# A change to a kernel

A Trainium2 kernel in raw Bass. Each change is traced through the code before it is run; then its result is given, and at the end why.

## The inputs

From the reference program:

~~~python
kernel_name = 'mk_cond_resid_d2_seqx_r2_a4591e'
_drawn_inputs = setup_inputs
def setup_inputs(seed: int=0):
    np.random.seed(seed)
    _w = jnp.asarray
    def _rec_inputs():
        import jax
        import jax.numpy as jnp
        _rk = jax.random.key(seed)
        x = -7.109e-05 + 0.9999 * jax.random.normal(jax.random.fold_in(_rk, 1), (8, 512, 2048), jnp.float32)
        _lenS = 512 - jax.random.randint(jax.random.fold_in(_rk, 7), (8,), 0, max(1, 512 // 4) + 1, jnp.int32)
        _lenS2 = 512 - jax.random.randint(jax.random.fold_in(_rk, 8), (8,), 0, max(1, 512 // 4) + 1, jnp.int32)
        itok_B_0_15 = jax.random.randint(jax.random.fold_in(_rk, 11), (8,), 0, 16, jnp.int32)
        itok_B_9_3973 = jax.random.randint(jax.random.fold_in(_rk, 12), (8,), 9, 1987, jnp.int32)
        return (x, itok_B_0_15, itok_B_9_3973)
    x, itok_B_0_15, itok_B_9_3973 = _rec_inputs()
    def _L0_cond_setup():
        import jax, jax.numpy as jnp
        import numpy as np
        MAX_LORAS = 16
        IN, OUT = (2048, 2048)
        B, S = (8, 1024)
        key = jax.random.key(seed)
        k1, k2, k3 = jax.random.split(key, 3)
        x = jax.random.normal(k1, (B, S, IN), dtype=jnp.float32)
        adapter_ids = jax.random.randint(k2, (B,), 0, MAX_LORAS)
        weight = jax.random.normal(k3, (MAX_LORAS, OUT, IN), dtype=jnp.float32) * 0.02
        return {'x': x, 'adapter_ids': adapter_ids, 'weight': weight}
    _L0_cond_all = _L0_cond_setup()
    _L0_cond_in = {k: v for k, v in _L0_cond_all.items() if k in ('weight',)}
    del _L0_cond_all
    def _L1_cond_setup():
        import jax, jax.numpy as jnp
        import numpy as np
        from jax import lax
        B, E, T = (32, 256, 2048)
        K = 5
        PAD = (K - 1) // 2
        key = jax.random.key(seed)
        k1, k2, k3 = jax.random.split(key, 3)
        x = jax.random.normal(k1, (B, E, T), dtype=jnp.float32)
        length = jax.random.randint(k2, (B,), 1, T + 1, dtype=jnp.int64)
        conv_w = jax.random.normal(k3, (1, 1, K), dtype=jnp.float32) * (1.0 / np.sqrt(K))
        return {'x': x, 'length': length, 'conv_w': conv_w}
    _L1_cond_all = _L1_cond_setup()
    _L1_cond_in = {k: v for k, v in _L1_cond_all.items() if k in ('conv_w',)}
    del _L1_cond_all
    return {'x': x, 'itok_B_0_15': itok_B_0_15, 'itok_B_9_3973': itok_B_9_3973, 'L0_cond_weight': _L0_cond_in['weight'], 'L1_cond_conv_w': _L1_cond_in['conv_w']}
def setup_inputs(seed=0):
    import zlib
    import numpy as np
    out = dict(_drawn_inputs(seed))
    spreads = {}
    factors = {'L1_cond_conv_w': 4.09}
    for name, (base, spread) in spreads.items():
        noise = np.random.default_rng([zlib.crc32(name.encode()), seed]).standard_normal(out[name].shape)
        drawn = base * np.exp(spread * noise) if base else spread * noise
        out[name] = jnp.asarray(drawn.astype(out[name].dtype))
    for name, factor in factors.items():
        out[name] = (out[name] * factor).astype(out[name].dtype)
    return out
~~~

## The kernel

This version passes the check below. Parts that the changes do not touch are left out, as marked.

~~~python
from contextlib import ExitStack
import concourse.bass as bass
from concourse import mybir
ALU = mybir.AluOpType
ACT = mybir.ActivationFunctionType
AX_X = mybir.AxisListType.X
F32 = mybir.dt.float32
F32R = mybir.dt.float32r
BF16 = mybir.dt.bfloat16
I32 = mybir.dt.int32
P = 128
BLK = 32
QUADS = P // BLK
ROWS = 512
HALF = 256
ORDER = [("C", 0, 0), ("C", 0, 1), ("C", 0, 2), ("C", 0, 3), ("P", 2, 0), ("P", 2, 1),
# ... lines 17 to 28 stand in the diff
X_HI = [("u", 0), ("u", 1), ("u", 2), ("u", 3), ("P", 2), ("P", 1), ("P", 4), ("P", 5), ("P", 6), ("P", 3), ("P", 7)]
X_LO_POOL = [("P", 2), ("P", 1), ("P", 4)]
X_LO_DVE = [("u", 0), ("u", 1), ("u", 2), ("u", 3), ("P", 5), ("P", 6), ("P", 3), ("P", 7)]
S_ORDER = [S1, S3, S2, S4]
S_NAMES = ["S1", "S3", "S2", "S4"]
def lora_gate_program(nc, x, adapter_ids, lengths, weight, conv_w, out):
    B, S, D = x.shape
    ADAPTERS, OUT_DIM, _ = weight.shape
    TAPS = conv_w.shape[-1]
    PAD = (TAPS - 1) // 2
    assert S == ROWS and OUT_DIM == D and D == 4 * ROWS
    CHUNKS = OUT_DIM // ROWS
    ST = S // P
    PAIRS = CHUNKS // 2
    N = B * PAIRS
    PAIR_COLS = 2 * ROWS
    ZS = 4
    RAWS = 6
    LOAD_INC = 16 * QUADS
# ... lines 48 to 83 stand in the diff
        return len(X_LO_POOL) * b + X_LO_POOL.index(what) + 1
    def x_los_dve(b, what):
        return len(X_LO_DVE) * b + X_LO_DVE.index(what) + 1
    def sums_made(b, name):
        return len(S_NAMES) * b + S_NAMES.index(name) + 1
    T_ORDER = [(1, 0), (1, 1), (2, 0), (2, 1), (3, 0), (3, 1), (4, 0), (4, 1)]
    def ts_made(n, r, v):
        return len(T_ORDER) * n + T_ORDER.index((r, v)) + 1
    def row_sums(b):
        return 12 * (b + 1)
    with ExitStack() as ctx:
        def sb(name, shape, dt=F32):
            return ctx.enter_context(nc.sbuf_tensor(name, shape, dt))
        def sem(name):
            return ctx.enter_context(nc.semaphore(name))
        with nc.sbuf_tensor("xs32", [P, 14, 4, HALF], F32) as xs32:
# ... lines 100 to 103 left out
        ring_hi = sb("ring_hi", [P, RING, 2 * ROWS], F32R)
        ring_lo = sb("ring_lo", [P, RING, 2 * ROWS], F32R)
        wblk = sb("wblk", [P, 4, 4, ROWS])
        wcl = sb("wcl", [P, 8, ROWS])
        raw = [sb(f"raw{i}", [P, ZS, HALF]) for i in range(RAWS)]
# ... lines 109 to 126 left out
        psum = ctx.enter_context(nc.psum_tensor("psum", [P, 4, 2, ROWS], F32))
# ... lines 128 to 131 left out
        raw_loaded = [sem(f"raw_loaded{i}") for i in range(RAWS)]
        turned = sem("turned")
        t_made = sem("t_made")
        s_made = sem("s_made")
        hi_ready = sem("hi_ready")
        lo_pool = sem("lo_pool")
# ... lines 138 to 141 left out
        unit_used = sem("unit_used")
        acc_read = sem("acc_read")
        residual_loaded = [[sem(f"residual_loaded{p}{h}") for h in range(2)] for p in range(PAIRS)]
# ... lines 145 to 152 left out
        stored = [[sem(f"stored{p}{h}") for h in range(2)] for p in range(PAIRS)]
# ... lines 154 to 159 left out
            return area32(u)
        def chunk_cols(n, c):
            m = PAIRS * (n % PAIRS) + c
            return slice(m * ROWS, (m + 1) * ROWS)
# ... lines 164 to 173 stand in the diff
            def load(name, source):
                s = PIECE[name]
# ... lines 176 to 183 stand in the diff
                load(("w", n, c, g, z), w_v[bass.ds(adapter, 1), PAIRS * (n % PAIRS) + c, z, g])
            def load_residual(b, p):
                if b == 0 and p == 1:
                    sp.wait_ge(setup_steps, SETUP_STEPS)
                for h in (1, 0):
                    if b > 0:
                        sp.wait_ge(stored[p][h], b * 16)
                    sp.dma_start(x1[:, 2 * h:2 * h + 2, p * PAIR_COLS:(p + 1) * PAIR_COLS],
                                 res_v[bass.ds(b, 1), p, h].rearrange("n p t j -> (n p) t j")
# ... lines 193 to 212 stand in the diff
                    load_residual(b, 0)
                if p == PAIRS - 1 and n + 1 < N:
                    for g in (1, 0):
                        for z in range(ZS):
                            load_x(b + 1, g, z)
                    adapter = adapter_of(b + 1)
# ... lines 219 to 228 left out
            for p in range(PAIRS):
                for h in range(2):
                    sp.wait_ge(stored[p][h], B * 16)
        @block.vector
        def _(dve):
# ... lines 234 to 238 left out
            def prepare_lengths():
# ... lines 240 to 257 left out
            def prepare_band():
                term = x1[:, 1, PAIR_COLS:PAIR_COLS + 3 * P].rearrange("p (n m) -> p n m", n=3)
                distance = x1[:, 0, PAIR_COLS:PAIR_COLS + 3 * P].rearrange("p (n m) -> p n m", n=3)
                dve.wait_ge(iota_ready, 2)
                chain(nc.vector.tensor_scalar(band[:, :, :], distance, 0.0, taps[:, 0:1],
                                              ALU.is_equal, ALU.mult))
                for j in range(1, TAPS):
                    chain(nc.vector.tensor_scalar(term, distance, float(j), taps[:, j:j + 1],
                                                  ALU.is_equal, ALU.mult))
                    chain(nc.vector.tensor_tensor(band[:, :, :], band[:, :, :], term, ALU.add))
            def turn(name, to):
# ... lines 269 to 297 stand in the diff
                if b > 0:
                    dve.wait_ge(unit_used, used(PAIRS * b - 1, ("P", 6, 1) if z >= ZS // 2 else ("P", 5, 1)))
                rows = slice(z % 2 * P, (z % 2 + 1) * P)
                at = A21 if z >= ZS // 2 else A11
                turn(("x", b, 0, z), xs32[:, at:at + 2].rearrange("p a j r -> p (a j) r")[:, :, rows])
            def lo_plain_x(b, u):
                dve.wait_ge(x_hi_ready, x_his(b, ("u", u)))
                ks = slice(2 * u, 2 * u + 2)
                nc.vector.tensor_tensor(xc_lo[:, ks, :].rearrange("p k r -> p (k r)"), x_staged(u),
                                        xc_hi[:, ks, :].rearrange("p k r -> p (k r)").bitcast(F32),
                                        ALU.subtract).then_inc(x_lo_dve, 1)
            def lo_x(b, r, source):
                hi, lo = AREA[r]
                dve.wait_ge(x_hi_ready, x_his(b, ("P", r)))
                nc.vector.tensor_tensor(area(lo), area32(source), area(hi).bitcast(F32),
                                        ALU.subtract).then_inc(x_lo_dve, 1)
            def lo_x5(b):
                dve.wait_ge(x_lo_pool, x_los_pool(b, ("P", 2)))
                dve.wait_ge(s_made, sums_made(b, "S4"))
                lo_x(b, 5, S1)
            def sum_x(b, name, a, c, op):
                to = S_ORDER[S_NAMES.index(name)]
                nc.vector.tensor_tensor(area32(to), area32(a), area32(c), op).then_inc(s_made, 1)
            def make_s1(b):
                if b > 0:
                    dve.wait_ge(unit_used, used(PAIRS * b - 1, ("P", 3, 1)))
                dve.wait_ge(turned, turns("x", b, 0, ZS - 1))
                sum_x(b, "S1", A21, A22, ALU.add)
            def make_s32(b):
                if b > 0:
                    dve.wait_ge(unit_used, used(PAIRS * b - 1, ("P", 7, 1)))
                sum_x(b, "S3", A11, A21, ALU.subtract)
                dve.wait_ge(s_made, sums_made(b, "S3"))
                sum_x(b, "S2", S1, A11, ALU.subtract)
            def make_s4(b):
                dve.wait_ge(s_made, sums_made(b, "S2"))
                sum_x(b, "S4", A12, S2, ALU.subtract)
# ... lines 335 to 341 stand in the diff
                nc.vector.tensor_tensor(wblk_half(to, v), wblk_half(a, v), wblk_half(c, v),
                                        ALU.subtract).then_inc(t_made, 1)
            def make_t1(n, v):
                dve.wait_ge(turned, turns("w", n, 1, 0, ZS - 1))
                dve.wait_ge(lo_dve, dve_los(n, ("P", 1, v)))
                make_t(n, 1, v)
            def make_t2(n, v):
                dve.wait_ge(lo_dve, dve_los(n, ("P", 5, v)))
                make_t(n, 2, v)
            def make_t3(n, v):
                dve.wait_ge(t_made, ts_made(n, 1, v))
                make_t(n, 3, v)
            def make_t4(n, v):
                dve.wait_ge(lo_pool, pool_los(n, ("P", 3, v)))
                dve.wait_ge(t_made, ts_made(n, 3, v))
                make_t(n, 4, v)
            def add(n, name, acc, h, c, after=None):
                p = n % PAIRS
                dve.wait_ge(residual_loaded[p][h], (n // PAIRS + 1) * 16)
                if after is not None:
                    dve.wait_ge(acc_read, reads(n, after))
                part_of = x1[:, 2 * h:2 * h + 2, chunk_cols(n, c)]
                nc.vector.tensor_tensor(part_of, psum[:, acc], part_of, ALU.add).then_inc(acc_read, 1)
            def add_cl21(n):
                dve.wait_ge(unit_used, used(n, ("C", 0, 3)))
# ... lines 367 to 391 stand in the diff
            def masked_sums(b, tiles, after):
                n = PAIRS * b + PAIRS - 1
                first = dve.value_load(start_i[0:1, b:b + 1], min_val=0, max_val=D - ROWS)
                dve.wait_ge(acc_read, reads(n, after))
                for t in tiles:
# ... lines 397 to 399 left out
                    nc.vector.scalar_tensor_tensor(
# ... lines 401 to 403 left out
                        accum_out=part[:, t, CHUNKS - 1:CHUNKS]).then_inc(masked_summed, 1)
            def row_means(b):
                dve.wait_ge(row_summed, row_sums(b))
                dve.wait_ge(masked_summed, ST * (b + 1))
# ... lines 408 to 411 left out
                nc.vector.tensor_reduce(mean[:, 1:ST + 1], weighed[:, :, :], AX_X, ALU.add).then_inc(mean_ready, 1)
            def finish_pair(n):
                add_b21(n)
                if n % PAIRS == PAIRS - 1:
# ... lines 416 to 462 stand in the diff
                add_e1(n)
                if p == 0:
                    lo_x(b, 6, S2)
                make_t3(n, 0)
                make_t3(n, 1)
                add_g11(n)
                if p == 0:
                    lo_x(b, 3, S4)
                    lo_x(b, 7, S3)
                if ahead:
                    for z in range(ZS):
                        turn_plain_x(b + 1, z)
# ... lines 475 to 482 stand in the diff
                make_t4(n, 0)
                make_t4(n, 1)
                if ahead:
                    lo_plain_x(b + 1, 0)
                    lo_plain_x(b + 1, 1)
                    make_s1(b + 1)
                if n + 1 < N:
                    turn_blocks(n + 1, 0)
                add_s3(n)
                if n + 1 < N:
# ... lines 493 to 500 stand in the diff
                    lo_plain_x(b + 1, 2)
            finish_pair(N - 1)
            assert step[0] == SETUP_STEPS
        @block.scalar
        def _(act):
            def load_head(name, source):
                s = PIECE[name]
# ... lines 508 to 520 stand in the diff
                elif u[1] == 3:
# ... lines 522 to 532 stand in the diff
                nc.scalar.copy(area(AREA[r][0]), area32(source)).then_inc(x_hi_ready, 1)
            def round_x2(b):
                act.wait_ge(x_lo_dve, x_los_dve(b, ("u", 0)))
                act.wait_ge(turned, turns("x", b, 0, ZS - 1))
                round_x(2, A12)
            def round_x1(b):
                act.wait_ge(x_lo_dve, x_los_dve(b, ("u", 2)))
                round_x(1, A11)
            def round_x4(b):
                if b > 0:
                    act.wait_ge(unit_used, used(PAIRS * b - 1, ("P", 4, 1)))
                round_x(4, A22)
            def round_x5(b):
                act.wait_ge(s_made, sums_made(b, "S2"))
                act.wait_ge(x_lo_pool, x_los_pool(b, ("P", 1)))
                round_x(5, S1)
            def round_x6(b):
                act.wait_ge(x_lo_pool, x_los_pool(b, ("P", 4)))
                act.wait_ge(s_made, sums_made(b, "S2"))
                round_x(6, S2)
            def round_x3(b):
                act.wait_ge(s_made, sums_made(b, "S4"))
                act.wait_ge(x_lo_dve, x_los_dve(b, ("P", 5)))
                round_x(3, S4)
            def round_x7(b):
                act.wait_ge(s_made, sums_made(b, "S3"))
                round_x(7, S3)
            summed = [0]
            def row_sum(n, c, h, after):
                m = PAIRS * (n % PAIRS) + c
                if m == CHUNKS - 1:
                    return
                act.wait_ge(acc_read, reads(n, after))
                for t in range(2 * h, 2 * h + 2):
                    if summed[0] > 0:
                        act.wait_ge(row_summed, summed[0])
                    nc.scalar.activation(junk[:, 1, :], x1[:, t, chunk_cols(n, c)], ACT.Copy,
                                         accum_out=part[:, t, m:m + 1]).then_inc(row_summed, 1)
                    summed[0] += 1
            def open_gate(b):
                act.wait_ge(conv_ready, b + 1)
                nc.scalar.activation(gate[:, :], psum[:, EPS, 0, 0:ST], ACT.Sigmoid).then_inc(gate_read, 1)
                act.wait_ge(gate_read, b + 1)
                nc.scalar.add(gate1[:, :], gate[:, :], 1.0).then_inc(gate_ready, 1)
# ... lines 577 to 580 left out
                nc.scalar.mul(x1[:, t, cols], x1[:, t, cols], gate1[:, t:t + 1]).then_inc(scaled, 1)
                scalings[0] += 1
            def store(b, p, h):
# ... lines 584 to 621 stand in the diff
                if p == 0:
                    round_x1(b)
                if closing:
# ... lines 625 to 634 left out
                if closing:
                    scale(0, 1)
                    store(b - 1, 0, 0)
                if closing:
# ... lines 639 to 646 stand in the diff
                    scale(1, 2)
                round_w(n, ("C", 1, 0))
                if closing:
# ... lines 650 to 686 left out
        def _(pool):
            distance = x1[:, 0, PAIR_COLS:PAIR_COLS + 3 * P].rearrange("p (n m) -> p n m", n=3)
            for n, shift in enumerate((0, -P, P)):
                last = nc.gpsimd.iota(distance[:, n, :], pattern=[[-1, P]], base=shift + PAD,
                                      channel_multiplier=1, allow_small_or_imprecise_dtypes=True)
            last.then_inc(iota_ready, 1)
            nc.gpsimd.iota(column[:, :], pattern=[[1, ROWS]], base=0, channel_multiplier=0,
                           allow_small_or_imprecise_dtypes=True).then_inc(iota_ready, 1)
            def lo_w(n, u):
                g = unit(n, u)
# ... lines 697 to 703 stand in the diff
                hi, lo = AREA[r]
                pool.wait_ge(x_hi_ready, x_his(b, ("P", r)))
                nc.gpsimd.tensor_tensor(area(lo), area32(source), area(hi).bitcast(F32),
                                        ALU.subtract).then_inc(x_lo_pool, 1)
            for n in range(N):
# ... lines 709 to 714 stand in the diff
                lo_w(n, ("P", 2, 0))
                if p == 0:
                    pool.wait_ge(x_lo_dve, x_los_dve(b, ("u", 3)))
                    lo_x(b, 1, A11)
# ... lines 719 to 734 left out
        def _(pe):
            def wait_lo(n, u):
                if u in ON_DVE:
# ... lines 738 to 748 stand in the diff
                        nc.tensor.matmul(acc, xc_hi[:, 2 * w + k, rows], hi, start=first(t) and k == 0, stop=False,
                                         skip_group_check=True)
                        nc.tensor.matmul(acc, xc_lo[:, 2 * w + k, rows], hi, start=False, stop=False,
# ... lines 752 to 758 stand in the diff
                                              start=False, stop=last and k == 1, skip_group_check=True)
                return mm
            def chunk_unit(n, c, w):
                u = ("C", c, w)
                pe.wait_ge(hi_ready, unit(n, u) + 1)
                if n % PAIRS == 0 and c == 0:
                    pe.wait_ge(x_lo_dve, x_los_dve(n // PAIRS, ("u", w)))
                return u
            def product(n, r, acc, first):
                b = n // PAIRS
                hi, lo = AREA[r]
                for v in range(2):
                    u = ("P", r, v)
                    g = unit(n, u)
                    pe.wait_ge(hi_ready, g + 1)
# ... lines 774 to 793 left out
                    mm.then_inc(unit_used, 1)
            def convolve(b):
                acc = psum[:, EPS, 0, 0:ST]
                pe.wait_ge(mean_ready, b + 1)
                pe.wait_ge(acc_read, reads(PAIRS * b + PAIRS - 1, "e12"))
# ... lines 799 to 816 stand in the diff
                product(n, 5, EPS, True)
                u = chunk_unit(n, 1, 0)
                pe.wait_ge(acc_read, reads(n, "cl21"))
                plain(n, u, (2, 3), lambda t: True, False)
                pe.wait_ge(acc_read, reads(n, "e1"))
                plain(n, u, (0, 1), lambda t: False, False).then_inc(unit_used, 1)
                pe.wait_ge(acc_read, reads(n, "s1"))
                product(n, 6, BETA, False)
                u = chunk_unit(n, 1, 1)
                plain(n, u, (2, 3, 0, 1), lambda t: False, False).then_inc(unit_used, 1)
                product(n, 3, EPS, False)
                pe.wait_ge(acc_read, reads(n, "s2"))
                product(n, 7, BETA, False)
                for w in (2, 3):
                    u = chunk_unit(n, 1, w)
                    plain(n, u, (2, 3, 0, 1), lambda t: False, w == 3).then_inc(unit_used, 1)
                pe.wait_ge(acc_read, reads(n, "s3"))
# ... lines 834 to 853 left out
~~~

## The check

Each version is built for the chip and then run in the instruction-level simulator with its race detector on. The run must end, and the outputs must be finite and agree with the reference within bounds. A version can fail by a data race, a semaphore race, a deadlock, NaN or inf, wrong values, a read of memory that it has not written, or a refusal by the build. The simulator fills memory that was never written with NaN and refuses most reads of bytes that still belong to an earlier tile.

## Change 1, to the kernel above

~~~diff
--- before.py
+++ after.py
@@ -17,12 +17,15 @@
          ("P", 1, 0), ("P", 1, 1), ("P", 5, 0), ("P", 5, 1), ("C", 1, 0), ("P", 6, 0), ("P", 6, 1),
          ("C", 1, 1), ("P", 3, 0), ("P", 3, 1), ("P", 7, 0), ("P", 7, 1), ("C", 1, 2), ("C", 1, 3),
          ("P", 4, 0), ("P", 4, 1)]
+ORDER_FIRST = [("C", c, u) for c in range(2) for u in range(4)] + [("P", r, v) for r in (2, 1, 5, 6, 3, 7, 4) for v in range(2)]
 UNITS = len(ORDER)
 UNIT = {u: i for i, u in enumerate(ORDER)}
+UNIT_FIRST = {u: i for i, u in enumerate(ORDER_FIRST)}
 RING = 3
 ON_DVE = [("P", 1, 0), ("P", 1, 1), ("P", 5, 0), ("P", 5, 1)]
 BETA, CL, GAMMA, EPS = range(4)
 READS = ["cl21", "s1", "e1", "g11", "s2", "s3", "e12", "cl22", "b21"]
+READS_FIRST = ["cl22", "cl21", "g11", "s1", "e1", "e12a", "s2", "e12", "s3", "b21"]
 AREA = {2: (0, 1), 1: (2, 3), 5: (4, 5), 6: (7, 6), 3: (8, 9), 7: (10, 11), 4: (12, 13)}
 A11, A12, A21, A22 = 4, 5, 6, 7
 S1, S2, S3, S4 = 8, 6, 11, 9
@@ -48,36 +51,43 @@
     SETUP_STEPS = 12 + 2 * (CHUNKS - 1) + 1 + 2 * (TAPS - 1)
     x_v = x.rearrange("n (z c b) (q g i) -> n z g q b c i", z=ZS, b=BLK, q=QUADS, g=2)
     w_v = weight.rearrange("a (m z c b) (q g i) -> a m z g q b c i", m=CHUNKS, z=ZS, b=BLK, q=QUADS, g=2)
+    x_first = x.rearrange("n (c b) (q g i) -> n g q b c i", b=BLK, q=QUADS, g=2)
+    w_first = weight.rearrange("a (m c b) (q g i) -> a m g q b c i", m=CHUNKS, b=BLK, q=QUADS, g=2)
     res_v = x.rearrange("n (h t p) (r j) -> n r h p t j", h=2, p=P, r=PAIRS)
     out_v = out.rearrange("n (h t p) (r j) -> n r h p t j", h=2, p=P, r=PAIRS)
-    pieces = []
-    for z in range(ZS):
-        pieces += [("x", 0, 1, z), ("w", 0, 0, 1, z)]
+    pieces = [("x first", 0), ("w first", 0), ("x first", 1), ("w first", 1),
+              ("x next", 0), ("x next", 1), ("w next", 0), ("w next", 1)]
+    pieces += [("w", 0, 1, 1, z) for z in range(ZS)]
     pieces += [("x", 0, 0, z) for z in range(ZS)] + [("w", 0, 0, 0, z) for z in range(ZS)]
+    pieces += [("w", 0, 1, 0, z) for z in range(ZS)]
     for n in range(N):
-        pieces += [("w", n, 1, 0, z) for z in range(ZS)]
-        pieces += [("w", n, 1, 1, z) for z in range(ZS)]
+        if n > 0:
+            pieces += [("w", n, 1, 0, z) for z in range(ZS)]
+            pieces += [("w", n, 1, 1, z) for z in range(ZS)]
         if n + 1 < N:
             if n % PAIRS == PAIRS - 1:
                 pieces += [("x", n // PAIRS + 1, 1, z) for z in range(ZS)]
                 pieces += [("x", n // PAIRS + 1, 0, z) for z in range(ZS)]
             pieces += [("w", n + 1, 0, 0, z) for z in range(ZS)]
             pieces += [("w", n + 1, 0, 1, z) for z in range(ZS)]
-    HEAD = 14
+    HEAD = 12
     PIECE = {name: s for s, name in enumerate(pieces)}
     def turns(*name):
         return PIECE[name] + 1
     def unit(n, u):
-        return UNITS * n + UNIT[u]
+        return UNITS * n + UNIT[u] if n > 0 else UNIT_FIRST[u]
     def used(n, u):
         return unit(n, u) + 1
     def dve_los(n, u):
         return len(ON_DVE) * n + ON_DVE.index(u) + 1
     def pool_los(n, u):
-        before = sum(v not in ON_DVE for v in ORDER[:UNIT[u] + 1])
+        order = ORDER if n > 0 else ORDER_FIRST
+        before = sum(v not in ON_DVE for v in order[:order.index(u) + 1])
         return (UNITS - len(ON_DVE)) * n + before
     def reads(n, name):
-        return len(READS) * n + READS.index(name) + 1
+        if n == 0:
+            return READS_FIRST.index(name) + 1
+        return len(READS_FIRST) + len(READS) * (n - 1) + READS.index(name) + 1
     def x_his(b, what):
         return len(X_HI) * b + X_HI.index(what) + 1
     def x_los_pool(b, what):
@@ -164,10 +174,23 @@
         def wblk_half(slot, v):
             return wblk[:, slot, 2 * v:2 * v + 2, :].rearrange("p j o -> p (j o)")
         SLOT_OF = {2: 1, 1: 0, 5: 0, 6: 0, 3: 3, 7: 2, 4: 3}
-        def unit_source(u):
+        def unit_source(n, u):
+            if n == 0 and u[:2] == ("C", 1):
+                return wblk_half(2 + u[2] // 2, u[2] % 2)
             if u[0] == "C":
                 return wcl[:, 2 * u[2]:2 * u[2] + 2, :].rearrange("p k o -> p (k o)")
             return wblk_half(SLOT_OF[u[1]], u[2])
+        def raw_part(s, q, source):
+            runs = source.shape[-1]
+            return raw[s % RAWS][BLK * q:BLK * (q + 1)].rearrange("p c i -> p (c i)").rearrange("p (c i) -> p c i", i=runs)
+        def first_x(u):
+            return x_first[bass.ds(0, 1), 1][:, :, :, :, u * 2 * BLK:(u + 1) * 2 * BLK]
+        def first_w(u, adapter):
+            return w_first[bass.ds(adapter, 1), 0, 1][:, :, :, :, u * 2 * BLK:(u + 1) * 2 * BLK]
+        def next_x(h):
+            return x_first[bass.ds(0, 1), 1][:, :, :, 8 * h:8 * (h + 1), 4 * BLK:8 * BLK]
+        def next_w(h, adapter):
+            return w_first[bass.ds(adapter, 1), 0, 1][:, :, :, 8 * h:8 * (h + 1), 4 * BLK:8 * BLK]
         @block.sync
         def _(sp):
             sp.dma_start(ids[:, :], adapter_ids.rearrange("(a n) -> a n", a=1)).then_inc(ids_loaded, 16)
@@ -176,8 +199,8 @@
                 if s >= RAWS:
                     sp.wait_ge(turned, s - RAWS + 1)
                 for q in range(QUADS // 2 if s < HEAD else QUADS):
-                    sp.dma_start(raw[s % RAWS][BLK * q:BLK * (q + 1)],
-                                 source[:, q].rearrange("n b c i -> (n b) c i")).then_inc(raw_loaded[s % RAWS], 16)
+                    sp.dma_start(raw_part(s, q, source), source[:, q].rearrange("n b c i -> (n b) c i")
+                                 ).then_inc(raw_loaded[s % RAWS], 16)
             def load_x(b, g, z):
                 load(("x", b, g, z), x_v[bass.ds(b, 1), z, g])
             def load_w(n, c, g, z, adapter):
@@ -193,20 +216,25 @@
                                  ).then_inc(residual_loaded[p][h], 16)
             def adapter_of(b):
                 return sp.value_load(ids[0:1, b:b + 1], min_val=0, max_val=ADAPTERS - 1)
-            load_x(0, 1, 0)
+            load(("x first", 0), first_x(0))
             sp.wait_ge(ids_loaded, 16)
             adapter = adapter_of(0)
-            load_w(0, 0, 1, 0, adapter)
-            for z in range(1, ZS):
-                load_x(0, 1, z)
-                load_w(0, 0, 1, z, adapter)
+            load(("w first", 0), first_w(0, adapter))
+            load(("x first", 1), first_x(1))
+            load(("w first", 1), first_w(1, adapter))
+            for h in range(2):
+                load(("x next", h), next_x(h))
+            for h in range(2):
+                load(("w next", h), next_w(h, adapter))
+            for z in range(ZS):
+                load_w(0, 1, 1, z, adapter)
             for z in range(ZS):
                 load_x(0, 0, z)
             for z in range(ZS):
                 load_w(0, 0, 0, z, adapter)
             for n in range(N):
                 b, p = n // PAIRS, n % PAIRS
-                for g in range(2):
+                for g in range(2 if n > 0 else 1):
                     for z in range(ZS):
                         load_w(n, 1, g, z, adapter)
                 if p == 0:
@@ -269,29 +297,27 @@
                 s = PIECE[name]
                 dve.wait_ge(raw_loaded[s % RAWS], LOAD_INC * (s // RAWS + 1))
                 nc.vector.transpose(to.rearrange("p t (c b) -> p t c b", b=BLK),
-                                    raw[s % RAWS][:, :, :].rearrange("p c (t i) -> p t c i", i=BLK)
+                                    raw[s % RAWS][:, :, :].rearrange("p c i -> p (c i)").rearrange(
+                                        "p (c t i) -> p t c i", t=to.shape[1], i=BLK)
                                     ).then_inc(turned, 1)
             def turn_blocks(n, c):
-                if n > 0 or c == 1:
-                    if c == 0:
-                        dve.wait_ge(lo_pool, pool_los(n - 1, ("P", 6, 1)))
-                    elif n > 0:
-                        dve.wait_ge(lo_pool, pool_los(n - 1, ("P", 4, 1)))
-                    if n > 0:
-                        dve.wait_ge(t_made, ts_made(n - 1, 4, 1))
+                if n > 0:
+                    dve.wait_ge(lo_pool, pool_los(n - 1, ("P", 4, 1) if c == 1 else ("P", 6, 1)))
+                    dve.wait_ge(t_made, ts_made(n - 1, 4, 1))
+                elif c == 1:
+                    dve.wait_ge(lo_pool, pool_los(0, ("C", 1, 3)))
                 for z in range(ZS):
                     turn(("w", n, c, 0, z),
                          wblk[:, 2 * c:2 * c + 2].rearrange("p s j o -> p (s j) o")[:, :, z * P:(z + 1) * P])
             def turn_plain(n, c):
                 if c == 1:
                     dve.wait_ge(lo_pool, pool_los(n, ("C", 0, 3)))
-                elif n > 0:
-                    dve.wait_ge(lo_pool, pool_los(n - 1, ("C", 1, 3)))
+                else:
+                    dve.wait_ge(lo_pool, pool_los(n - 1, ("C", 1 if n > 1 else 0, 3)))
                 for z in range(ZS):
                     turn(("w", n, c, 1, z), wcl[:, :, z * P:(z + 1) * P])
             def turn_plain_x(b, z):
-                if b > 0:
-                    dve.wait_ge(unit_used, used(PAIRS * b - 1, ("P", 1, 1)))
+                dve.wait_ge(unit_used, used(PAIRS * b - 1, ("P", 1, 1)))
                 turn(("x", b, 1, z), xs32[:, 0:4].rearrange("p a j r -> p (a j r)").rearrange(
                     "p (k r) -> p k r", r=ROWS)[:, :, z * P:(z + 1) * P])
             def turn_block_x(b, z):
@@ -335,7 +361,7 @@
             def lo_w(n, u):
                 g = unit(n, u)
                 dve.wait_ge(hi_ready, g + 1)
-                nc.vector.tensor_tensor(ring_lo[:, g % RING, :], unit_source(u),
+                nc.vector.tensor_tensor(ring_lo[:, g % RING, :], unit_source(n, u),
                                         ring_hi[:, g % RING, :].bitcast(F32), ALU.subtract).then_inc(lo_dve, 1)
             def make_t(n, r, v):
                 to, a, c = {1: (0, 2, 0), 2: (0, 3, 0), 3: (2, 3, 2), 4: (3, 1, 0)}[r]
@@ -367,25 +393,28 @@
                 add(n, "cl21", CL, 1, 0)
             def add_g11(n):
                 dve.wait_ge(unit_used, used(n, ("P", 2, 1)))
-                add(n, "g11", GAMMA, 0, 0, "s1")
+                add(n, "g11", GAMMA, 0, 0, "s1" if n > 0 else None)
             def add_s1(n):
                 dve.wait_ge(unit_used, used(n, ("P", 1, 1)))
-                add(n, "s1", BETA, 0, 0)
+                add(n, "s1", BETA, 0, 0, "g11" if n == 0 else None)
             def add_e1(n):
                 dve.wait_ge(unit_used, used(n, ("P", 5, 1)))
-                add(n, "e1", EPS, 1, 1)
+                add(n, "e1", EPS if n > 0 else GAMMA, 1, 1, "cl22" if n == 0 else None)
+            def add_e12a():
+                dve.wait_ge(unit_used, used(0, ("P", 5, 1)))
+                add(0, "e12a", GAMMA, 0, 1)
             def add_s2(n):
                 dve.wait_ge(unit_used, used(n, ("P", 6, 1)))
-                add(n, "s2", BETA, 0, 1)
+                add(n, "s2", BETA, 0, 1, "e12a" if n == 0 else None)
             def add_s3(n):
                 dve.wait_ge(unit_used, used(n, ("P", 7, 1)))
                 add(n, "s3", BETA, 1, 1, "e1")
             def add_e12(n):
-                dve.wait_ge(unit_used, used(n, ("C", 1, 3)))
+                dve.wait_ge(unit_used, used(n, ("C", 1, 3) if n > 0 else ("P", 3, 1)))
                 add(n, "e12", EPS, 0, 1, "s2")
             def add_cl22(n):
                 dve.wait_ge(unit_used, used(n, ("C", 1, 3)))
-                add(n, "cl22", CL, 1, 1, "s3")
+                add(n, "cl22", CL if n > 0 else BETA, 1, 1, "s3" if n > 0 else None)
             def add_b21(n):
                 dve.wait_ge(unit_used, used(n, ("P", 4, 1)))
                 add(n, "b21", BETA, 1, 0, "cl21")
@@ -416,47 +445,75 @@
                     b = n // PAIRS
                     masked_sums(b, range(2, ST), "b21")
                     row_means(b)
-            for z in range(ZS):
-                turn_plain_x(0, z)
-                turn(("w", 0, 0, 1, z), wcl[:, :, z * P:(z + 1) * P])
-            turn_block_x(0, 0)
-            turn_block_x(0, 1)
-            lo_plain_x(0, 0)
-            turn_block_x(0, 2)
-            turn_block_x(0, 3)
-            lo_plain_x(0, 1)
-            turn_blocks(0, 0)
+            staged = xs32[:, 0:4].rearrange("p a j r -> p (a j r)").rearrange("p (k r) -> p k r", r=ROWS)
+            for u in range(2):
+                turn(("x first", u), staged[:, 2 * u:2 * u + 2, :])
+                turn(("w first", u), wcl[:, 2 * u:2 * u + 2, :])
+                lo_plain_x(0, u)
+            for h in range(2):
+                turn(("x next", h), staged[:, 4:8, h * HALF:(h + 1) * HALF])
+            for h in range(2):
+                turn(("w next", h), wcl[:, 4:8, h * HALF:(h + 1) * HALF])
             lo_plain_x(0, 2)
             lo_plain_x(0, 3)
+            for z in range(ZS):
+                turn(("w", 0, 1, 1, z),
+                     wblk[:, 2:4].rearrange("p s j o -> p (s j) o")[:, :, z * P:(z + 1) * P])
+            for z in range(ZS):
+                turn_block_x(0, z)
             make_s1(0)
-            for n in range(N):
+            make_s32(0)
+            make_s4(0)
+            turn_blocks(0, 0)
+            turn_blocks(0, 1)
+            prepare_lengths()
+            prepare_band()
+            lo_x5(0)
+            lo_x(0, 6, S2)
+            add_cl22(0)
+            lo_w(0, ("P", 1, 0))
+            make_t1(0, 0)
+            add_cl21(0)
+            lo_w(0, ("P", 1, 1))
+            make_t1(0, 1)
+            add_g11(0)
+            lo_w(0, ("P", 5, 0))
+            make_t2(0, 0)
+            lo_w(0, ("P", 5, 1))
+            make_t2(0, 1)
+            lo_x(0, 3, S4)
+            add_s1(0)
+            lo_x(0, 7, S3)
+            make_t3(0, 0)
+            make_t3(0, 1)
+            add_e1(0)
+            add_e12a()
+            add_s2(0)
+            make_t4(0, 0)
+            make_t4(0, 1)
+            turn_blocks(1, 0)
+            add_e12(0)
+            turn_plain(1, 0)
+            add_s3(0)
+            for n in range(1, N):
                 b, p = n // PAIRS, n % PAIRS
                 ahead = p == PAIRS - 1 and n + 1 < N
-                if n > 0:
-                    finish_pair(n - 1)
+                finish_pair(n - 1)
                 turn_blocks(n, 1)
                 if p == 0:
-                    if b > 0:
-                        lo_plain_x(b, 3)
+                    lo_plain_x(b, 3)
                     make_s32(b)
-                if n > 0:
-                    if p == 0:
-                        make_s4(b)
-                    turn_plain(n, 1)
-                    if p == 0:
-                        lo_x5(b)
+                    make_s4(b)
+                turn_plain(n, 1)
+                if p == 0:
+                    lo_x5(b)
                 lo_w(n, ("P", 1, 0))
                 make_t1(n, 0)
                 lo_w(n, ("P", 1, 1))
                 make_t1(n, 1)
-                if n == 0:
-                    make_s4(b)
                 lo_w(n, ("P", 5, 0))
                 make_t2(n, 0)
                 lo_w(n, ("P", 5, 1))
-                if n == 0:
-                    lo_x5(b)
-                    turn_plain(n, 1)
                 add_cl21(n)
                 add_s1(n)
                 make_t2(n, 1)
@@ -475,8 +532,6 @@
                     for z in range(ZS // 2):
                         turn_block_x(b + 1, z)
                 add_s2(n)
-                if n == 0:
-                    prepare_lengths()
                 if ahead:
                     for z in range(ZS // 2, ZS):
                         turn_block_x(b + 1, z)
@@ -493,8 +548,6 @@
                     turn_plain(n + 1, 0)
                 add_e12(n)
                 add_cl22(n)
-                if n == 0:
-                    prepare_band()
                 if p == PAIRS - 1:
                     masked_sums(b, range(2), "e12")
                 if ahead:
@@ -508,13 +561,17 @@
                 if s >= RAWS:
                     act.wait_ge(turned, s - RAWS + 1)
                 for q in range(QUADS // 2, QUADS):
-                    act.dma_start(raw[s % RAWS][BLK * q:BLK * (q + 1)],
-                                  source[:, q].rearrange("n b c i -> (n b) c i")).then_inc(raw_loaded[s % RAWS], 16)
+                    act.dma_start(raw_part(s, q, source), source[:, q].rearrange("n b c i -> (n b) c i")
+                                  ).then_inc(raw_loaded[s % RAWS], 16)
+            def load_head_w(z):
+                load_head(("w", 0, 1, 1, z), w_v[bass.ds(adapter, 1), 1, z, 1])
             def round_w(n, u):
                 g = unit(n, u)
                 if g >= RING:
                     act.wait_ge(unit_used, g - RING + 1)
-                if u[0] == "C":
+                if n == 0 and u[:2] == ("C", 0):
+                    act.wait_ge(turned, turns("w first", u[2]) if u[2] < 2 else turns("w next", 1))
+                elif u[0] == "C":
                     act.wait_ge(turned, turns("w", n, u[1], 1, ZS - 1))
                 elif u[1] in (1, 2):
                     act.wait_ge(turned, turns("w", n, 0, 0, ZS - 1))
@@ -522,11 +579,13 @@
                     act.wait_ge(turned, turns("w", n, 1, 0, ZS - 1))
                 else:
                     act.wait_ge(t_made, ts_made(n, {5: 1, 6: 2, 7: 3, 4: 4}[u[1]], u[2]))
-                nc.scalar.copy(ring_hi[:, g % RING, :], unit_source(u)).then_inc(hi_ready, 1)
+                nc.scalar.copy(ring_hi[:, g % RING, :], unit_source(n, u)).then_inc(hi_ready, 1)
             def round_plain_x(b, u):
                 if b > 0:
                     act.wait_ge(unit_used, used(PAIRS * b - 1, ("C", 1, u)))
-                act.wait_ge(turned, turns("x", b, 1, ZS - 1))
+                    act.wait_ge(turned, turns("x", b, 1, ZS - 1))
+                else:
+                    act.wait_ge(turned, turns("x first", u) if u < 2 else turns("x next", 1))
                 nc.scalar.copy(xc_hi[:, 2 * u:2 * u + 2, :].rearrange("p k r -> p (k r)"), x_staged(u)
                                ).then_inc(x_hi_ready, 1)
             def round_x(r, source):
@@ -584,38 +643,62 @@
                 act.wait_ge(scaled, scalings[0])
                 act.dma_start(out_v[bass.ds(b, 1), p, h].rearrange("n p t j -> (n p) t j"),
                               x1[:, 2 * h:2 * h + 2, p * PAIR_COLS:(p + 1) * PAIR_COLS]).then_inc(stored[p][h], 16)
-            load_head(("x", 0, 1, 0), x_v[bass.ds(0, 1), 0, 1])
+            load_head(("x first", 0), first_x(0))
             act.wait_ge(ids_loaded, 16)
             adapter = act.value_load(ids[0:1, 0:1], min_val=0, max_val=ADAPTERS - 1)
-            load_head(("w", 0, 0, 1, 0), w_v[bass.ds(adapter, 1), 0, 0, 1])
-            for z in range(1, ZS):
-                load_head(("x", 0, 1, z), x_v[bass.ds(0, 1), z, 1])
-                load_head(("w", 0, 0, 1, z), w_v[bass.ds(adapter, 1), 0, z, 1])
-            for z in range(ZS):
-                load_head(("x", 0, 0, z), x_v[bass.ds(0, 1), z, 0])
-            for z in range(HEAD - 3 * ZS):
-                load_head(("w", 0, 0, 0, z), w_v[bass.ds(adapter, 1), 0, z, 0])
+            load_head(("w first", 0), first_w(0, adapter))
+            load_head(("x first", 1), first_x(1))
+            load_head(("w first", 1), first_w(1, adapter))
+            for h in range(2):
+                load_head(("x next", h), next_x(h))
+            round_plain_x(0, 0)
+            load_head(("w next", 0), next_w(0, adapter))
+            round_w(0, ("C", 0, 0))
+            load_head(("w next", 1), next_w(1, adapter))
+            round_plain_x(0, 1)
+            load_head_w(0)
+            round_w(0, ("C", 0, 1))
+            load_head_w(1)
+            load_head_w(2)
+            load_head_w(3)
+            round_plain_x(0, 2)
+            round_plain_x(0, 3)
+            round_w(0, ("C", 0, 2))
             act.dma_start(len_i[:, :], lengths.rearrange("(a n) -> a n", a=1).to_broadcast([P, B])
                           ).then_inc(consts_loaded, 16)
             act.dma_start(taps[:, :], conv_w.rearrange("a b k -> (a b) k").to_broadcast([P, TAPS])
                           ).then_inc(consts_loaded, 16)
+            round_w(0, ("C", 0, 3))
             for u in range(4):
-                round_plain_x(0, u)
-                if u < RING:
-                    round_w(0, ("C", 0, u))
-            for n in range(N):
+                round_w(0, ("C", 1, u))
+            round_x2(0)
+            round_x1(0)
+            round_x4(0)
+            round_w(0, ("P", 2, 0))
+            round_x5(0)
+            round_x6(0)
+            round_w(0, ("P", 2, 1))
+            for r in (1, 5, 6, 3, 7, 4):
+                for v in range(2):
+                    round_w(0, ("P", r, v))
+                if r == 1:
+                    round_x3(0)
+                elif r == 5:
+                    round_x7(0)
+                elif r == 6:
+                    row_sum(0, 0, 0, "s1")
+            for n in range(1, N):
                 b, p = n // PAIRS, n % PAIRS
                 ahead = p == PAIRS - 1 and n + 1 < N
-                closing = p == 0 and b > 0
-                if n > 0:
-                    round_w(n, ("C", 0, 0))
-                    if closing:
-                        round_plain_x(b, 3)
-                    round_w(n, ("C", 0, 1))
-                    round_w(n, ("C", 0, 2))
-                    row_sum(n - 1, 1, 0, "e12")
-                    row_sum(n - 1, 1, 1, "cl22")
-                    row_sum(n - 1, 0, 1, "b21")
+                closing = p == 0
+                round_w(n, ("C", 0, 0))
+                if closing:
+                    round_plain_x(b, 3)
+                round_w(n, ("C", 0, 1))
+                round_w(n, ("C", 0, 2))
+                row_sum(n - 1, 1, 0, "e12")
+                row_sum(n - 1, 1, 1, "cl22" if n > 1 else "s3")
+                row_sum(n - 1, 0, 1, "b21")
                 if p == 0:
                     round_x2(b)
                 round_w(n, ("C", 0, 3))
@@ -639,8 +722,6 @@
                     round_x5(b)
                 round_w(n, ("P", 1, 0))
                 round_w(n, ("P", 1, 1))
-                if n == 0:
-                    round_x5(b)
                 round_w(n, ("P", 5, 0))
                 round_w(n, ("P", 5, 1))
                 if closing:
@@ -697,7 +778,7 @@
                 pool.wait_ge(hi_ready, g + 1)
                 for k in range(2):
                     half = slice(k * ROWS, (k + 1) * ROWS)
-                    last = nc.gpsimd.tensor_tensor(ring_lo[:, g % RING, half], unit_source(u)[:, half],
+                    last = nc.gpsimd.tensor_tensor(ring_lo[:, g % RING, half], unit_source(n, u)[:, half],
                                                    ring_hi[:, g % RING, half].bitcast(F32), ALU.subtract)
                 last.then_inc(lo_pool, 1)
             def lo_x(b, r, source):
@@ -709,6 +790,15 @@
                 b, p = n // PAIRS, n % PAIRS
                 for u in range(4):
                     lo_w(n, ("C", 0, u))
+                if n == 0:
+                    for u in range(4):
+                        lo_w(n, ("C", 1, u))
+                    for r, source in ((2, A12), (1, A11), (4, A22)):
+                        lo_x(b, r, source)
+                    for r in (2, 6, 3, 7, 4):
+                        for v in range(2):
+                            lo_w(n, ("P", r, v))
+                    continue
                 if p == 0:
                     pool.wait_ge(x_lo_dve, x_los_dve(b, ("u", 1)))
                     lo_x(b, 2, A12)
@@ -738,11 +828,15 @@
                     pe.wait_ge(lo_dve, dve_los(n, u))
                 else:
                     pe.wait_ge(lo_pool, pool_los(n, u))
+            def plain_at(n, c, t):
+                if t < 2:
+                    return EPS if c else GAMMA
+                return BETA if n == 0 and c else CL
             def plain(n, u, tiles, first, last):
                 _, c, w = u
                 g = unit(n, u)
                 for t in tiles:
-                    acc = psum[:, (EPS if c else GAMMA) if t < 2 else CL, t % 2, :]
+                    acc = psum[:, plain_at(n, c, t), t % 2, :]
                     rows = slice(t * P, (t + 1) * P)
                     for k in range(2):
                         hi = ring_hi[:, g % RING, k * ROWS:(k + 1) * ROWS]
@@ -752,7 +846,7 @@
                                          skip_group_check=True)
                 wait_lo(n, u)
                 for t in tiles:
-                    acc = psum[:, (EPS if c else GAMMA) if t < 2 else CL, t % 2, :]
+                    acc = psum[:, plain_at(n, c, t), t % 2, :]
                     rows = slice(t * P, (t + 1) * P)
                     for k in range(2):
                         mm = nc.tensor.matmul(acc, xc_hi[:, 2 * w + k, rows], ring_lo[:, g % RING, k * ROWS:(k + 1) * ROWS],
@@ -799,18 +893,33 @@
                 nc.tensor.matmul(acc, band[:, 0, :], mean[:, 1:ST + 1], start=True, stop=False)
                 nc.tensor.matmul(acc, band[:, 1, :], mean[:, 0:ST], start=False, stop=False)
                 nc.tensor.matmul(acc, band[:, 2, :], mean[:, 2:ST + 2], start=False, stop=True).then_inc(conv_ready, 1)
-            for n in range(N):
+            for c in range(2):
+                for w in range(4):
+                    u = chunk_unit(0, c, w)
+                    plain(0, u, range(ST), lambda t: w == 0, w == 3 and c == 0).then_inc(unit_used, 1)
+            product(0, 2, GAMMA, False)
+            pe.wait_ge(acc_read, reads(0, "cl22"))
+            product(0, 1, BETA, True)
+            pe.wait_ge(acc_read, reads(0, "g11"))
+            product(0, 5, GAMMA, True)
+            pe.wait_ge(acc_read, reads(0, "s1"))
+            product(0, 6, BETA, False)
+            product(0, 3, EPS, False)
+            pe.wait_ge(acc_read, reads(0, "s2"))
+            product(0, 7, BETA, False)
+            pe.wait_ge(acc_read, reads(0, "s3"))
+            product(0, 4, BETA, False)
+            for n in range(1, N):
                 b, p = n // PAIRS, n % PAIRS
                 for w in range(4):
                     u = chunk_unit(n, 0, w)
-                    if w == 0 and n > 0:
-                        pe.wait_ge(acc_read, reads(n - 1, "cl22"))
+                    if w == 0:
+                        pe.wait_ge(acc_read, reads(n - 1, "cl22" if n > 1 else "e12"))
                     plain(n, u, range(ST), lambda t: w == 0, w == 3).then_inc(unit_used, 1)
                     if w == 1 and p == 0 and b > 0:
                         convolve(b - 1)
                 product(n, 2, GAMMA, False)
-                if n > 0:
-                    pe.wait_ge(acc_read, reads(n - 1, "b21"))
+                pe.wait_ge(acc_read, reads(n - 1, "b21"))
                 product(n, 1, BETA, True)
                 if p == 0 and b > 0:
                     pe.wait_ge(gate_read, b)
~~~

### Trace

1. The diff, in order.
 - New `ORDER_FIRST`, `UNIT_FIRST` and `READS_FIRST` for pair 0, with `unit`, `pool_los` and `reads` branching on n.
 - `x_first`, `w_first` views, a new `pieces` order, and HEAD 14 to 12.
 - `unit_source(n, u)`: chunk 1 of pair 0 comes from wblk slots 2 and 3. New `raw_part` and first/next source helpers.
 - SP and ACT load orders change. `turn` takes t from `to.shape[1]`.
 - `turn_blocks`, `turn_plain` and `turn_plain_x` waits change, as do the adds (BETA, GAMMA, new e12a).
 - DVE, ACT and PE each get a straight-line pair 0, and their loops start at 1; Pool handles pair 0 in an `if n == 0` branch of its loop. The Pool waits on u1 and u3 are absent for pair 0.

2. Shapes. `x_first[ds(0,1),1]` is [1,4,32,16,256]. `first_x(u)` keeps i = 64u..64u+63, so one q gives [32,16,64], or 1024 elements. A raw row is 4*256 = 1024, so `raw_part` fits. `next_x(h)` gives [32,8,128], again 1024. In `turn`, t=2 gives c=16 and i=32 into [P,2,512]. t=4 gives c=8 into [P,4,256]. Old pieces give t=8, c=4. Columns 64u map to k=2u,2u+1, columns 128..255 to k=4..7, and rows 256h to the matching output columns. Every element of the eight staged k rows and of wcl is written once.

3. Do piece numbers match every queue? x first 0 is 0, w first 0 is 1, then 2,3; x next 4,5; w next 6,7; ("w",0,1,1,z) 8..11; x block 12..15; w(0,0,0) 16..19; w(0,1,0) 20..23; w(1,0,0) 24..27; w(1,0,1) 28..31. DVE turns in exactly this order, ending pair 0 with `turn_blocks(1, 0)`, `turn_plain(1, 0)`. SP skips g=1 by `range(2 if n > 0 else 1)`. ACT loads halves of 0..11 only, HEAD being 12, so each slot receives 4*16 = 64. Slot reuse waits for `turned` at s-5, which is reached only after the slot's earlier full count. No two loads of one slot are in flight together.

4. Head circularity? ACT `load_head(("w next", 0))` needs turned 1, `round_w(0, C00)` needs 2, w next 1 needs 2, `round_plain_x(0,1)` needs 3, piece 8 needs 3, C01 needs 4, and pieces 9,10,11 need 4,5,6. DVE makes turns 1,2, then `lo_plain_x(0,0)` needs x_hi 1, which ACT gives after turned 1. Turns 3,4 follow, then x_hi 2, which needs only turned 3. Turns 5..8 need pieces 4..7, already issued by then. u2 and u3 rounds need turned 6. The head flows.

5. Unit numbers. C00..C03 are 0..3, C10..C13 4..7, P2 8,9, P1 10,11, P5 12,13, P6 14,15, P3 16,17, P7 18,19, P4 20,21: 22 = UNITS. ACT and PE use this order. Pool does 8 C units, then P2,P6,P3,P7,P4: 18 increments, matching `(UNITS - len(ON_DVE)) * n`. DVE does P1,P5. Ring reuse: g=7 waits unit_used 5, and each low write waits for hi_ready of its own g, so ring_lo is free as well.

6. Chunk 1 staging: k = 4s+j in `wblk[:, 2:4]`. `wblk_half(2 + u//2, u%2)` selects k=2u,2u+1, correct. Overwrite: `turn_blocks(0, 1)` waits lo_pool 8, the C13 low part, which itself followed the ACT copy. C13 needs only C10 used, and neither needs DVE beyond turned 12. Closed both for the race and for the cycle.

7. Staged plain x shares area indices 0..3 with the P2 and P1 areas, apparently through an alias in the omitted lines. Pool pair 0 calls `lo_x` for 2 then 1, writing areas 1 and 3, without waiting for u1 or u3. Can DVE still be reading them? The Pool waits for x_hi P2 or P1. ACT reached those only past `act.wait_ge(turned, turns("x", b, 0, ZS - 1))`, i.e. 16. The sixteenth transpose follows `lo_plain_x(0, 3)` by eight transposes on DVE. The Trainium skill's VectorE page says the next op does not issue until the pipe empties, and the PSUM page calls its queue strict FIFO, so those subtractions have finished reading. The stale-read warning there concerns a same-engine read after write, not this overwrite. The ACT reads precede through its own order and x_hi count 4 before 5. Transitively ordered.

8. Other x areas. round_x5 writes 4 (A11) after S2 and Pool P1. round_x6 writes 7 (A22) after Pool P4 and S2. lo_x5 writes 5 (A12) after Pool P2 and S4. lo 6 is in place on S2 after S4. round_x3 writes 8 (S1) after x_lo P5. The sequences u0..3,P2,P1,P4,P5,P6,P3,P7 on ACT and u0..3,P5,P6,P3,P7 on DVE equal `X_HI` and `X_LO_DVE`.

9. PSUM and arithmetic. Old sums: out11 = C0+P2+P1; out21 = C0+P1+P6+P7+P4; out12 = P5+P1+P6+P3+C1; out22 = P5+P1+P6+P7+C1. New: GAMMA C0+P2 (g11), CL C0 (cl21), BETA C1 lower (cl22), EPS C1 upper plus P3 (e12), GAMMA P5 read twice (e1, e12a), BETA P1, +P6, +P7, +P4 (s1, s2, s3, b21). All four sums are whole.
 Clears: `lambda t: w == 0` starts EPS and BETA for c=1. P1 starts BETA after cl22, P5 starts GAMMA after g11. P3 continues EPS with no clear between. Each accumulator spans its own two banks.

10. Bank conflicts. P6 waits s1, P7 waits s2, P4 waits s3. Pair 1's chunk 0 waits `reads(0, "e12")` = 8, past cl21 (2) and e12a (6). EPS is free by then, and P1 of pair 1 waits b21 (10). DVE adds in order cl22, cl21, g11, s1, e1, e12a, s2, e12, s3, b21, the `READS_FIRST` order. Pair 1 starts at 10+1.
 x1 updates: s1 after g11, e1 after cl22, s2 after e12a, e12 after s2, s3 after e1, b21 after cl21. Row sums: s1 closes out11, e12 out12, s3 out22, b21 out21.

11. Late pair 0 cycle? DVE `lo_x5` needs Pool P2 and ACT x5; ACT x5 needs Pool P1, and Pool needs ACT x1: present first. `lo_w(P1,1)` needs g=11, unit_used 9, P2,0: Pool supplies. `lo_w(P5,1)` needs P1,0 used, after cl22, already added. s1 precedes ACT's `row_sum`. e1 needs P5 used (g11 done). s2 needs P6, e12 needs P3, s3 needs P7 after s2. t4 needs Pool P3, whose ring slot needs P5 used. `turn_plain(1,0)` waits lo_pool 4, the last wcl reader. No loop. T order is 1,1,2,2,3,3,4,4 as listed.

12. Setup: `prepare_lengths` and `prepare_band` keep their order; constants are issued by ACT before C03. Scratch of lengths, product's stop flags and the SP tail are left out of view. Residual (0,0) needs only turned 18.

13. Weighing: no printed line yields a fault. The riskiest new access is Pool's pair 0 `lo_x` over areas 1 and 3, closed by round_x2's wait for turned 16. The forecast is a pass, with remaining doubt on unseen lines.

Verdict before the run: it passes the check (chance of passing: 86 in 100).

### Result

The version passed the check.

## Why change 1 passed

A near version deadlocked:

~~~text
DeadlockException: Deadlock detected!
simulate(): machine quiescent with 18 timeline(s) still parked — deadlock:
  core 0 I-10121: parked on SemWait { wait: SyncWait { sync_type: semaphore, id: 113, ant_name: Some("hi_ready"), wait_mode: sem_ge_imm, wait_value: Some(21), wait_reg: None }, receive_overhead_ns: 35 }
  core 0 I-11386: parked on SemWait { wait: SyncWait { sync_type: semaphore, id: 120, ant_name: Some("acc_read"), wait_mode: sem_ge_imm, wait_value: Some(9), wait_reg: None }, receive_overhead_ns: 12 }
[cut]
~~~

From that version to this one:

~~~diff
--- before.py
+++ after.py
@@ -471,18 +471,18 @@
             lo_x5(0)
             lo_x(0, 6, S2)
-            lo_x(0, 3, S4)
-            lo_x(0, 7, S3)
+            add_cl22(0)
             lo_w(0, ("P", 1, 0))
             make_t1(0, 0)
-            add_cl22(0)
             add_cl21(0)
             lo_w(0, ("P", 1, 1))
             make_t1(0, 1)
+            add_g11(0)
             lo_w(0, ("P", 5, 0))
             make_t2(0, 0)
-            add_g11(0)
             lo_w(0, ("P", 5, 1))
             make_t2(0, 1)
+            lo_x(0, 3, S4)
             add_s1(0)
+            lo_x(0, 7, S3)
             make_t3(0, 0)
             make_t3(0, 1)
@@ -490,7 +490,7 @@
             add_e12a()
             add_s2(0)
-            turn_blocks(1, 0)
             make_t4(0, 0)
             make_t4(0, 1)
+            turn_blocks(1, 0)
             add_e12(0)
             turn_plain(1, 0)
@@ -679,11 +679,13 @@
             round_x6(0)
             round_w(0, ("P", 2, 1))
-            round_x3(0)
-            round_x7(0)
             for r in (1, 5, 6, 3, 7, 4):
-                if r == 3:
-                    row_sum(0, 0, 0, "s1")
                 for v in range(2):
                     round_w(0, ("P", r, v))
+                if r == 1:
+                    round_x3(0)
+                elif r == 5:
+                    round_x7(0)
+                elif r == 6:
+                    row_sum(0, 0, 0, "s1")
             for n in range(1, N):
                 b, p = n // PAIRS, n % PAIRS
~~~

The easiest place to break is the end of pair 0 on the DVE queue. `turn_blocks(1, 0)` overwrites wblk slots 0 and 1. It first waits `dve.wait_ge(t_made, ts_made(n - 1, 4, 1))`, which is t_made ≥ 8. Only `make_t4(0, 1)`, on the same queue, gives the eighth increment. Here both `make_t4` calls stand before `turn_blocks(1, 0)`, so the wait can be met. Its other wait, lo_pool ≥ 12, is met by Pool's second P6 low part.

The near version put `turn_blocks(1, 0)` first. By the code's order, DVE then parks with t_made at 6. `round_w` of ("P", 4, 0), unit 20, needs t_made 7, so hi_ready stays at 20. The message's hi_ready ≥ 21 is therefore likely Pool's `lo_w` for that unit. Its acc_read ≥ 9 matches PE's `reads(0, "s3")` before `product(0, 4, BETA, False)`, while DVE has stopped after s2, at 7. The message does not print the DVE wait; the code gives it.

The rule comes from the code: an in-order queue cannot wait for an increment that stands later in that queue.

The x-area reuse also holds. ACT's round of ("C", 1, 3) waits unit_used 5, which lies past PE's wait for x_lo_dve 4. All four plain-x subtractions are thus complete before `round_x2`.

On a chip. No chip run of this version is shown, and a pass in the simulator leaves that open.

The trace in hindsight. The forecast was right. Step 11 was the deciding step, with step 3's DVE order. Its "No loop" is true, but it lists only `turn_plain(1,0)` and never tests the t_made ≥ 8 wait of `turn_blocks(1, 0)`, the point where the near version hung.

Step 7 closes on "the next op does not issue until the pipe empties", yet the same VectorE page says a next op that is not held starts earlier. A firm closure that does not rest on this is unit_used 5 and x_lo_dve 4.

No printed number was found false on recount. Step 12 left the scratch of the lengths, the products' stop flags and the SP tail as unseen; the pass settles them for the simulator only.

To carry over. When a peeled first iteration reorders calls on an in-order queue, read the waits inside each moved helper, and check that any semaphore the same queue increments reaches the awaited count earlier in that queue.
